# A change to a kernel

A Trainium2 kernel in Tile for eight cores. Each change is traced through the code before it is run; then its result is given, and at the end why.

## The inputs

From the reference program:

~~~python
kernel_name = 'mk_seq_postln_d1_jaxref_r4_96a1fb'
_drawn_inputs = setup_float32
def setup_float32(seed: int=0):
    np.random.seed(seed)
    _w = jnp.asarray
    def _L0_attn_setup():
        import jax, jax.numpy as jnp
        import numpy as np
        B, T, D, H = (4, 512, 256, 16)
        HD = D // H
        NEG = -np.finfo(np.float32).max
        key = jax.random.key(0)
        ks = jax.random.split(key, 9)
        s = 1.0 / np.sqrt(D)
        return {'x': jax.random.normal(ks[0], (B, T, D), jnp.float32), 'wq': jax.random.normal(ks[1], (D, D), jnp.float32) * s, 'bq': jax.random.normal(ks[2], (D,), jnp.float32) * 0.02, 'wk': jax.random.normal(ks[3], (D, D), jnp.float32) * s, 'bk': jax.random.normal(ks[4], (D,), jnp.float32) * 0.02, 'wv': jax.random.normal(ks[5], (D, D), jnp.float32) * s, 'bv': jax.random.normal(ks[6], (D,), jnp.float32) * 0.02, 'wo': jax.random.normal(ks[7], (D, D), jnp.float32) * s, 'bo': jax.random.normal(ks[8], (D,), jnp.float32) * 0.02}
    _L0_attn_in = _L0_attn_setup()
    def _L0_ffn_setup():
        import jax, jax.numpy as jnp
        import numpy as np
        D_MODEL = 256
        D_FF = 1024
        NUM_EXPERTS = 8
        B, N = (16, 256)
        key = jax.random.key(0)
        ks = jax.random.split(key, 7)
        s_in = 1.0 / np.sqrt(D_MODEL)
        s_ff = 1.0 / np.sqrt(D_FF)
        return {'x': jax.random.normal(ks[0], (B, N, D_MODEL), dtype=jnp.float32), 'Wr': jax.random.uniform(ks[1], (D_MODEL, NUM_EXPERTS), jnp.float32, -s_in, s_in), 'br': jax.random.uniform(ks[2], (NUM_EXPERTS,), jnp.float32, -s_in, s_in), 'W1': jax.random.uniform(ks[3], (NUM_EXPERTS, D_MODEL, D_FF), jnp.float32, -s_in, s_in), 'b1': jax.random.uniform(ks[4], (NUM_EXPERTS, D_FF), jnp.float32, -s_in, s_in), 'W2': jax.random.uniform(ks[5], (NUM_EXPERTS, D_FF, D_MODEL), jnp.float32, -s_ff, s_ff), 'b2': jax.random.uniform(ks[6], (NUM_EXPERTS, D_MODEL), jnp.float32, -s_ff, s_ff)}
    _L0_ffn_in = _L0_ffn_setup()
    _d = {'L0_attn_x': _L0_attn_in['x'], 'L0_attn_wq': _L0_attn_in['wq'], 'L0_attn_bq': _L0_attn_in['bq'], 'L0_attn_wk': _L0_attn_in['wk'], 'L0_attn_bk': _L0_attn_in['bk'], 'L0_attn_wv': _L0_attn_in['wv'], 'L0_attn_bv': _L0_attn_in['bv'], 'L0_attn_wo': _L0_attn_in['wo'], 'L0_attn_bo': _L0_attn_in['bo'], 'L0_ffn_Wr': _L0_ffn_in['Wr'], 'L0_ffn_br': _L0_ffn_in['br'], 'L0_ffn_W1': _L0_ffn_in['W1'], 'L0_ffn_b1': _L0_ffn_in['b1'], 'L0_ffn_W2': _L0_ffn_in['W2'], 'L0_ffn_b2': _L0_ffn_in['b2']}
    _x0 = _d['L0_attn_x']
    _d['L0_attn_x'] = jax.random.normal(jax.random.fold_in(jax.random.key(0), 1), (4, 1024, 256), dtype=_x0.dtype)
    del _x0
    return _d
def setup_float32(seed=0):
    import zlib
    import numpy as np
    out = dict(_drawn_inputs(seed))
    spreads = {}
    factors = {'L0_attn_bq': 8.0,
     'L0_attn_bk': 64.0,
     'L0_attn_bo': 2.962,
     'L0_ffn_b1': 4.001,
     'L0_ffn_b2': 3.171,
     'L0_attn_bv': 2.737}
    for name, (base, spread) in spreads.items():
        noise = np.random.default_rng([zlib.crc32(name.encode()), seed]).standard_normal(out[name].shape)
        drawn = base * np.exp(spread * noise) if base else spread * noise
        out[name] = jnp.asarray(drawn.astype(out[name].dtype))
    for name, factor in factors.items():
        out[name] = (out[name] * factor).astype(out[name].dtype)
    return out
def setup_inputs():
    return {k: jnp.asarray(v).astype(jnp.bfloat16) for k, v in setup_float32(0).items()}
~~~

## The kernel

This version passes the check below. Lines that stand in the diff are not repeated here, as marked.

~~~python
import concourse.bass as bass
from concourse import mybir
from concourse.libnrt import get_dma_mask_from_physical, logical_to_physical_core_id, PhysicalAddress
from concourse.masks import make_identity
BF = mybir.dt.bfloat16
F32 = mybir.dt.float32
I32 = mybir.dt.int32
U32 = mybir.dt.uint32
ACT = mybir.ActivationFunctionType
ALU = mybir.AluOpType
ET = mybir.EngineType
EPS = 1e-5
GROUP = [list(range(8))]
def input_shard_spec():
    return {"L0_attn_x": (("core_a", "core_b"), None, None)}
def _route(arm, target):
    rp = logical_to_physical_core_id(target, arm.node_id_4)
    pa = PhysicalAddress.from_phys(rp, arm.node_id_4)
    return pa, get_dma_mask_from_physical(arm.pa.phys, rp)
def kernel(tc, ins, outs):
    nc = tc.nc
    out = outs[0]
    V, S, G, PE = nc.vector, nc.scalar, nc.gpsimd, nc.tensor
    x = ins["L0_attn_x"]
# ... lines 25 to 31 stand in the diff
        wo = sb.tile([128, 2, 256], BF, name="wo")
        brow = sb.tile([6, 128], BF, name="brow")
        b1row = sb.tile([64, 128], BF, name="b1row")
        bo = sb.tile([1, 256], BF, name="bo")
        b2 = sb.tile([1, 8, 256], BF, name="b2")
        br = sb.tile([1, 8], BF, name="br")
        wr = sb.tile([128, 2, 8], BF, name="wr")
# ... lines 39 to 53 stand in the diff
        nc.sync.dma_start(
            out=xo[:].rearrange("p n (o d) -> p n o d", o=1),
            in_=x[0].rearrange("(n p two) d -> p n two d", p=128, two=2)[:, :, bass.ds(par_sp, 1), :])
        nc.sync.dma_start(out=bo[:], in_=ins["L0_attn_bo"].rearrange("(o f) -> o f", o=1))
        nc.sync.dma_start(out=wr[:], in_=ins["L0_ffn_Wr"].rearrange("(k p) f -> p k f", p=128))
        nc.sync.dma_start(out=br[:], in_=ins["L0_ffn_br"].rearrange("(o f) -> o f", o=1))
        nc.sync.dma_start(out=b2[:], in_=ins["L0_ffn_b2"].rearrange("(o e) f -> o e f", o=1))
        nc.sync.dma_start(out=b1row[:], in_=ins["L0_ffn_b1"].rearrange("e (f p) -> (e f) p", p=128))
        for e in range(8):
            nc.sync.dma_start(out=w1[:, e], in_=ins["L0_ffn_W1"][e].rearrange("(k p) f -> p k f", p=128))
            nc.sync.dma_start(out=w2[:, e], in_=ins["L0_ffn_W2"][e].rearrange("(k p) f -> p k f", p=128))
# ... lines 65 to 70 stand in the diff
        qmask = sb.tile([128, 2], F32, name="qmask")
        V.memset(qmask[:], 1.0)
        for a in range(4):
            G.affine_select(out=qmask[32 * a:32 * a + 32, 0:1], in_=qmask[32 * a:32 * a + 32, 0:1], pattern=[[0, 1]],
                            compare_op=ALU.is_ge, fill=0.0, base=15, channel_multiplier=-1)
            G.affine_select(out=qmask[32 * a:32 * a + 32, 1:2], in_=qmask[32 * a:32 * a + 32, 1:2], pattern=[[0, 1]],
                            compare_op=ALU.is_ge, fill=0.0, base=-16, channel_multiplier=1)
        m2 = sb.tile([128, 2, 64], BF, name="m2")
        V.memset(m2[:], 1.0)
        for c in range(2):
            G.affine_select(out=m2[0:64, c], in_=m2[0:64, c], pattern=[[1, 64]], compare_op=ALU.is_ge, fill=0.0,
                            base=0, channel_multiplier=-1)
            G.affine_select(out=m2[64:128, c], in_=m2[64:128, c], pattern=[[1, 64]], compare_op=ALU.is_ge, fill=0.0,
                            base=-(1 - c), channel_multiplier=-1)
        par_g = G.partition_id() % 2
        mask = sb.tile([128, 2, 64], BF, name="mask")
        for r in range(2):
            G.tensor_copy(mask[:, r:r + 1, :], m2[:, bass.ds(par_g, 1), :])
        ones = sb.tile([128, 1], BF, name="ones")
# ... lines 90 to 95 stand in the diff
            pb = sb.tile([128, 2, 2, 1024], BF, name=f"pb{i}")
            V.memset(pb[:, :, :, 0:64], 0.0)
            pbuf.append(pb)
        va = []
        for t in range(4):
# ... lines 101 to 166 stand in the diff
            if t == 0:
                return [[(0, d), (1, d)]]
            if t == 1:
# ... lines 170 to 323 stand in the diff
            cc.wait_inc(cc.sems[4], 1, acquire=[rc[:]])
            tot = sb.tile([1, 8], F32, name="tot")
            V.tensor_add(tot[:], sc[:], rc[:])
            mx = sb.tile([1, 8], F32, name="mx")
            ix = sb.tile([1, 8], U32, name="ix")
            V.max(mx[:], tot[:])
# ... lines 330 to 359 stand in the diff
                for t in range(4):
                    if me:
                        pa, mk = _route(arm, root)
                        cc.remote_dma(ev_t[t][:, me], fin[t][:], remote_sem=cc.sems[t], pid=pa.pnc, routing_id=pa.rid,
                                      dma_engine_mask=mk)
                    else:
                        if t == 0:
                            cc.wait_entry_barrier(synchronizes=[e[:] for e in ev_t])
                        tot_inc = 0
                        for r in range(1, 8):
                            rp = logical_to_physical_core_id(root + r, arm.node_id_4)
                            tot_inc += bin(get_dma_mask_from_physical(rp, arm.pa.phys)).count("1")
                        cc.wait_inc(cc.sems[t], tot_inc, acquire=[ev_t[t][:]])
            for t in range(4):
# ... lines 374 to 383 stand in the diff
~~~

## The check

Each version is built for the chip and then run in the instruction-level simulator with its race detector on. The run must end, and the outputs must be finite and agree with the reference within bounds. A version can fail by a data race, a semaphore race, a deadlock, NaN or inf, wrong values, a read of memory that it has not written, or a refusal by the build. The simulator fills memory that was never written with NaN and refuses most reads of bytes that still belong to an earlier tile. Tile gives a tile its slot at its first write; tiles of one tag take their slots in the order in which the code first writes them, while other ready work may be reordered; a deadlock over slots is found when the kernel is built.

## Change 1, to the kernel above

~~~diff
--- before.py
+++ after.py
@@ -25,7 +25,6 @@
     with tc.sbuf_pool(name="sb", bufs=1) as sb, tc.sbuf_pool(name="wk", bufs=2) as wk, \
             tc.psum_pool(name="ps", bufs=1) as ps:
         xn = sb.tile([128, 8, 256], BF, name="xn")
-        xv = x[0].rearrange("(n p) d -> p n d", p=128)
         wq = sb.tile([128, 2, 256], BF, name="wq")
         wkk = sb.tile([128, 2, 256], BF, name="wkk")
         wv = sb.tile([128, 2, 256], BF, name="wv")
@@ -39,15 +38,17 @@
         xo = sb.tile([128, 4, 256], BF, name="xo")
         w1 = sb.tile([128, 8, 2, 1024], BF, name="w1")
         w2 = sb.tile([128, 8, 8, 256], BF, name="w2")
+        xv = x[0].rearrange("(n p) d -> p n d", p=128)
         def wview(nm):
             return ins[nm].rearrange("(k p) f -> p k f", p=128)
         nc.sync.dma_start(out=xn[:, 0:2], in_=xv[:, 0:2])
         S.dma_start(out=wkk[:], in_=wview("L0_attn_wk"))
         S.dma_start(out=wq[:], in_=wview("L0_attn_wq"))
         for i, nm in enumerate(("L0_attn_bq", "L0_attn_bk", "L0_attn_bv")):
-            nc.sync.dma_start(out=brow[2 * i:2 * i + 2, :], in_=ins[nm].rearrange("(m p) -> m p", p=128))
+            G.dma_start(out=brow[2 * i:2 * i + 2, :], in_=ins[nm].rearrange("(m p) -> m p", p=128))
+        nc.sync.dma_start(out=xn[:, 2:4], in_=xv[:, 2:4])
         nc.sync.dma_start(out=wv[:], in_=wview("L0_attn_wv"))
-        for t in range(1, 4):
+        for t in range(2, 4):
             nc.sync.dma_start(out=xn[:, 2 * t:2 * t + 2], in_=xv[:, 2 * t:2 * t + 2])
         par_sp = nc.sync.partition_id() % 2
         nc.sync.dma_start(out=wo[:], in_=wview("L0_attn_wo"))
@@ -65,6 +66,8 @@
         ident = sb.tile([128, 128], BF, name="ident")
         V.memset(ident[:], 0.0)
         make_identity(nc, ident[:], nomemset=True)
+        wz = sb.tile([128, 512], BF, name="wz")
+        V.memset(wz[:], 0.0)
         warm = sb.tile([1, 1], F32, name="warm")
         V.memset(warm[:], 0.0)
         S.activation(warm[:], warm[:], ACT.Exp)
@@ -90,6 +93,8 @@
         V.memset(ones[:], 1.0)
         onesr = sb.tile([1, 128], BF, name="onesr")
         V.memset(onesr[:], 1.0)
+        epst = sb.tile([128, 1], F32, name="epst")
+        V.memset(epst[:], EPS)
         NP = 4
         pbuf = []
         for i in range(NP):
@@ -101,66 +106,68 @@
             v_ = sb.tile([128, 2, 16, 17], BF, name=f"va{t}")
             V.memset(v_[:, :, :, 16:17], 1.0)
             va.append(v_)
+        rc = sb.tile([1, 8], F32, name="rc")
+        V.memset(rc[:], 0.0)
+        ev_t = [sb.tile([128, 8, 256], BF, name=f"every{t}") for t in range(4)]
+        wrf = sb.tile([128, 2, 8], F32, name="wrf")
+        brh = sb.tile([1, 8], F32, name="brh")
         par_pe = PE.partition_id() % 2
-        mbank = ps.tile([128, 2, 256], F32, name="mbank")
-        mcount = [0]
-        def misc(dt=F32):
-            h = mbank[:, mcount[0] % 2, :]
-            mcount[0] += 1
-            return h if dt == F32 else h.bitcast(BF)
+        def mi(dt=F32):
+            if dt == F32:
+                return ps.tile([128, 512], F32, name="mi", tag="mi", bufs=1)
+            return ps.tile([128, 1024], BF, name="mi", tag="mi", bufs=1)
+        def sct():
+            return ps.tile([128, 2, 512], F32, name="sc", tag="sc", bufs=3)
+        def obank():
+            return ps.tile([128, 512], F32, name="o", tag="o", bufs=1)
         bcol = sb.tile([128, 6], F32, name="bcol")
         xT = [sb.tile([128, 2, 2, 2, 64], BF, name=f"xT{t}") for t in range(4)]
         kT = [sb.tile([128, 2, 256], BF, name=f"kT{t}") for t in range(4)]
         qT = [sb.tile([128, 2, 2, 128], BF, name=f"qT{t}") for t in range(4)]
-        def chunk(t):
-            first = t == 0
-            p = misc(BF)
+        def ch_x(t, p, split=False):
             for kt in range(2):
                 for b in range(2):
-                    PE.transpose(p[:, (kt * 2 + b) * 128:(kt * 2 + b) * 128 + 128],
-                                 xn[:, 2 * t + b, kt * 128:kt * 128 + 128], ident[:])
+                    c = (kt * 2 + b) * 128
+                    PE.transpose(p[:, c:c + 128], xn[:, 2 * t + b, kt * 128:kt * 128 + 128], ident[:])
             for kt in range(2):
                 src = p[:, kt * 256:kt * 256 + 256].rearrange("p (b i two) -> p b two i", b=2, two=2)
-                if first and kt:
+                if split and kt:
                     S.copy(xT[t][:, kt], src)
                 else:
                     V.tensor_copy(xT[t][:, kt], src)
-            if first:
-                bp = misc(BF)
-                PE.transpose(bp[:, 0:6], brow[:], ident[0:6, 0:6])
-                V.tensor_copy(bcol[:], bp[:, 0:6])
-            pq = misc()
+        def ch_q(t, p):
             for m in range(2):
                 for kt in range(2):
-                    PE.matmul(pq[:, m * 128:m * 128 + 128], lhsT=wq[:, kt, m * 128:m * 128 + 128],
+                    PE.matmul(p[:, m * 128:m * 128 + 128], lhsT=wq[:, kt, m * 128:m * 128 + 128],
                               rhs=xT[t][:, kt, :, bass.ds(par_pe, 1), :].rearrange("p b o i -> p b (o i)"),
                               start=kt == 0, stop=kt == 1)
             for m in range(2):
-                for s in range(2):
-                    V.tensor_scalar(qT[t][:, m, s], pq[:, m * 128:m * 128 + 128], scalar1=bcol[:, m:m + 1],
-                                    scalar2=qmask[:, s:s + 1], op0=ALU.add, op1=ALU.mult)
+                V.scalar_tensor_tensor(
+                    qT[t][:, m], p[:, m * 128:m * 128 + 128].unsqueeze(1).to_broadcast([128, 2, 128]), bcol[:, m:m + 1],
+                    qmask[:].unsqueeze(2).to_broadcast([128, 2, 128]), op0=ALU.add, op1=ALU.mult)
+        def ch_k(t, p, act=False):
             for m in range(2):
-                pk = misc()
                 for kt in range(2):
-                    PE.matmul(pk[:, :], lhsT=wkk[:, kt, m * 128:m * 128 + 128],
+                    PE.matmul(p[:, m * 256:m * 256 + 256], lhsT=wkk[:, kt, m * 128:m * 128 + 128],
                               rhs=xT[t][:, kt].rearrange("p b two i -> p (b two i)"), start=kt == 0, stop=kt == 1)
-                if first:
-                    S.activation(kT[t][:, m], pk[:], ACT.Identity, bias=bcol[:, 2 + m:3 + m])
-                else:
-                    V.tensor_scalar(kT[t][:, m], pk[:], scalar1=bcol[:, 2 + m:3 + m], scalar2=None, op0=ALU.add)
+            if act:
+                for m in range(2):
+                    S.activation(kT[t][:, m], p[:, m * 256:m * 256 + 256], ACT.Identity, bias=bcol[:, 2 + m:3 + m])
+            else:
+                V.tensor_tensor(kT[t][:], p[:, 0:512].rearrange("p (m k) -> p m k", m=2),
+                                bcol[:, 2:4].unsqueeze(2).to_broadcast([128, 2, 256]), op=ALU.add)
+        def ch_v(t, p):
             for b in range(2):
-                pv = misc()
                 for kt in range(2):
-                    PE.matmul(pv[:, :], lhsT=xT[t][:, kt, b].rearrange("p two i -> p (two i)"), rhs=wv[:, kt],
-                              start=kt == 0, stop=kt == 1)
-                V.tensor_copy(va[t][:, b, :, 0:16], pv[:].rearrange("p (h d) -> p h d", h=16))
-        def kblk(k, m, rg):
-            return kT[k // 2][32 * rg:32 * rg + 32, m, (k % 2) * 128:(k % 2) * 128 + 128]
+                    PE.matmul(p[:, b * 256:b * 256 + 256], lhsT=xT[t][:, kt, b].rearrange("p two i -> p (two i)"),
+                              rhs=wv[:, kt], start=kt == 0, stop=kt == 1)
+            V.tensor_copy(va[t][:, :, :, 0:16], p[:, 0:512].rearrange("p (b h d) -> p b h d", b=2, h=16))
         def s_piece(dst, t, u, g, s, k):
             m, rg = u // 2, 2 * (u % 2) + g
             rows = slice(32 * rg, 32 * rg + 32)
             q = qT[t][rows, m, s, 64:128] if k == 2 * t + 1 else qT[t][rows, m, s, 0:128]
-            PE.matmul(dst, lhsT=kblk(k, m, rg), rhs=q, start=True, stop=True, tile_position=(32 * rg, 0))
+            PE.matmul(dst, lhsT=kT[k // 2][rows, m, (k % 2) * 128:(k % 2) * 128 + 128], rhs=q, start=True, stop=True,
+                      tile_position=(32 * rg, 0))
         def units(t):
             d = [2 * t + 1, 2 * t]
             rest = list(range(2 * t))
@@ -170,154 +177,213 @@
                 return [[(s, d + rest)] for s in range(2)]
             if t == 2:
                 return [[(0, d), (1, d)], [(0, rest)], [(1, rest)]]
-            return [[(s, d + rest[:2])] for s in range(2)] + [[(s, rest[2:])] for s in range(2)]
+            return [[(0, d + rest[:2])], [(0, rest[2:])], [(1, d + rest[:2])], [(1, rest[2:])]]
         def poff(t, k):
             return 64 if k == 2 * t + 1 else 128 if k == 2 * t else 256 + 128 * k
-        def quad(t, u, pb):
-            for un in units(t):
-                sp = ps.tile([128, 2, 512], F32, name="sc", tag="sc", bufs=3)
-                col = 0
-                segs = []
-                for s, blks in un:
-                    c0 = col
-                    for k in blks:
-                        w = 64 if k == 2 * t + 1 else 128
-                        for g in range(2):
-                            s_piece(sp[:, g, col:col + w], t, u, g, s, k)
-                        col += w
-                    segs.append((s, c0, col - c0, poff(t, blks[0])))
-                if len(segs) == 2:
-                    w, o = segs[0][2], segs[0][3]
-                    S.activation(pb[:, :, :, o:o + w], sp[:, :, 0:2 * w].rearrange("p g (s w) -> p g s w", s=2),
-                                 ACT.Exp, scale=0.25)
-                else:
-                    s, _, w, o = segs[0]
-                    S.activation(pb[:, :, s, o:o + w], sp[:, :, 0:w], ACT.Exp, scale=0.25)
-                if un[0][1][0] == 2 * t + 1:
-                    ss = [s for s, _ in un]
-                    tgt = pb[:, :, ss[0]:ss[-1] + 1, 64:192]
-                    n = len(ss)
-                    V.tensor_tensor(tgt, tgt, mask[:].rearrange("p a b -> p (a b)").unsqueeze(1).unsqueeze(1)
-                                    .to_broadcast([128, 2, n, 128]), op=ALU.mult)
-        def pv(t, u, pb, o):
-            m = u // 2
+        def unit(t, u, pb, un):
+            sp = sct()
+            col = 0
+            segs = []
+            for s, blks in un:
+                c0 = col
+                for k in blks:
+                    w = 64 if k == 2 * t + 1 else 128
+                    for g in range(2):
+                        s_piece(sp[:, g, col:col + w], t, u, g, s, k)
+                    col += w
+                segs.append((s, col - c0, poff(t, blks[0])))
+            s, w, o = segs[0]
+            n = len(segs)
+            if n == 2:
+                S.activation(pb[:, :, :, o:o + w], sp[:, :, 0:2 * w].rearrange("p g (s w) -> p g s w", s=2),
+                             ACT.Exp, scale=0.25)
+            else:
+                S.activation(pb[:, :, s, o:o + w], sp[:, :, 0:w], ACT.Exp, scale=0.25)
+            if un[0][1][0] == 2 * t + 1:
+                tgt = pb[:, :, s:s + n, 64:192]
+                V.tensor_tensor(tgt, tgt, mask[:].rearrange("p a b -> p (a b)").unsqueeze(1).unsqueeze(1)
+                                .to_broadcast([128, 2, n, 128]), op=ALU.mult)
+        def pv(t, u, s, pb, o):
             for g in range(2):
-                for s in range(2):
-                    h = 8 * m + 2 * (2 * (u % 2) + g) + s
-                    blks = [2 * t + 1, 2 * t] + list(range(2 * t))
-                    for i, k in enumerate(blks):
-                        off = 0 if k == 2 * t + 1 else poff(t, k)
-                        PE.matmul(o[:, h, :], lhsT=pb[:, g, s, off:off + 128], rhs=va[k // 2][:, k % 2, h, :],
-                                  start=i == 0, stop=i == len(blks) - 1)
+                h = 8 * (u // 2) + 2 * (2 * (u % 2) + g) + s
+                blks = [2 * t + 1, 2 * t] + list(range(2 * t))
+                for i, k in enumerate(blks):
+                    off = 0 if k == 2 * t + 1 else poff(t, k)
+                    PE.matmul(o[:, h, :], lhsT=pb[:, g, s, off:off + 128], rhs=va[k // 2][:, k % 2, h, :],
+                              start=i == 0, stop=i == len(blks) - 1)
         bop = sb.tile([1, 256], BF, name="bop")
         bvb = sb.tile([128, 2], BF, name="bvb")
         x1 = [sb.tile([128, 256], BF, name=f"x1_{t}") for t in range(4)]
-        x1T = [sb.tile([128, 2, 256], BF, name=f"x1T{t}") for t in range(2)]
+        x1T = sb.tile([128, 2, 512], BF, name="x1T")
         csum = sb.tile([128, 2, 4], F32, name="csum")
-        def rstd_dve(var, tag):
-            ve = wk.tile([128, 1], F32, name="ve", tag="ve" + tag)
+        b1T = sb.tile([128, 64], F32, name="b1T")
+        def rstd_dve(var):
+            nv = wk.tile([128, 1], F32, name="nv")
+            V.tensor_scalar(nv[:], var, scalar1=EPS, scalar2=-0.5, op0=ALU.add, op1=ALU.mult)
+            ve = wk.tile([128, 1], F32, name="ve")
             V.tensor_scalar(ve[:], var, scalar1=EPS, scalar2=None, op0=ALU.add)
-            y = wk.tile([128, 1], F32, name="y", tag="y" + tag)
-            V.tensor_scalar(y[:].bitcast(I32), ve[:].bitcast(I32), scalar1=1, scalar2=None,
-                            op0=ALU.logical_shift_right)
-            V.tensor_scalar(y[:].bitcast(I32), y[:].bitcast(I32), scalar1=-1, scalar2=0x5f3759df,
+            y = wk.tile([128, 1], F32, name="y")
+            V.tensor_scalar(y[:].bitcast(I32), ve[:].bitcast(I32), scalar1=-0.5, scalar2=float(0x5f3759df),
                             op0=ALU.mult, op1=ALU.add)
-            a = wk.tile([128, 1], F32, name="a", tag="a" + tag)
+            a = wk.tile([128, 1], F32, name="a")
             for _ in range(3):
-                V.scalar_tensor_tensor(a[:], y[:], ve[:], y[:], op0=ALU.mult, op1=ALU.mult)
-                V.tensor_scalar(a[:], a[:], scalar1=-0.5, scalar2=1.5, op0=ALU.mult, op1=ALU.add)
-                V.tensor_tensor(y[:], y[:], a[:], op=ALU.mult)
+                V.scalar_tensor_tensor(a[:], y[:], nv[:], y[:], op0=ALU.mult, op1=ALU.mult)
+                V.scalar_tensor_tensor(y[:], a[:], 1.5, y[:], op0=ALU.add, op1=ALU.mult)
             return y
-        def rstd_act(var, tag):
-            sd = wk.tile([128, 1], F32, name="sd", tag="sd" + tag)
+        def rstd_act(var):
+            sd = wk.tile([128, 1], F32, name="sd")
             S.activation(sd[:], var, ACT.Sqrt, bias=epst[:])
-            y = wk.tile([128, 1], F32, name="yy", tag="yy" + tag)
+            y = wk.tile([128, 1], F32, name="yy")
             V.reciprocal(y[:], sd[:])
             return y
-        epst = sb.tile([128, 1], F32, name="epst")
-        V.memset(epst[:], EPS)
-        def layernorm(dst, y_ps, tag, use_act):
-            st = wk.tile([128, 6], F32, name="st", tag="st" + tag)
+        def stats(y_ps):
+            st = wk.tile([128, 6], F32, name="st")
             V.bn_stats(out=st[:], in_=y_ps)
-            mv = wk.tile([128, 2], F32, name="mv", tag="mv" + tag)
+            mv = wk.tile([128, 2], F32, name="mv")
             V.bn_aggr(out=mv[:], in_=st[:])
-            r = rstd_act(mv[:, 1:2], tag) if use_act else rstd_dve(mv[:, 1:2], tag)
-            V.tensor_scalar(dst, y_ps, scalar1=mv[:, 0:1], scalar2=r[:], op0=ALU.subtract, op1=ALU.mult)
-        def post(t, o, last):
-            if t == 0:
-                pbo = misc()
-                V.tensor_copy(bvb[:], bcol[:, 4:6])
-                for kt in range(2):
-                    PE.matmul(pbo[0:1, :], lhsT=bvb[:, kt:kt + 1], rhs=wo[:, kt], start=kt == 0, stop=False)
-                PE.matmul(pbo[0:1, :], lhsT=ones[0:1, :], rhs=bo[:], start=False, stop=True)
-                V.tensor_copy(bop[:], pbo[0:1, :])
-            rec = wk.tile([128, 16], F32, name="rec", tag="rec")
+            return mv
+        def scale_shift(dst, src, mv, r):
+            V.tensor_scalar(dst, src, scalar1=mv[:, 0:1], scalar2=r[:], op0=ALU.subtract, op1=ALU.mult)
+        def p_bo():
+            p = mi()
+            for kt in range(2):
+                PE.matmul(p[0:1, 0:256], lhsT=bvb[:, kt:kt + 1], rhs=wo[:, kt], start=kt == 0, stop=False)
+            PE.matmul(p[0:1, 0:256], lhsT=ones[0:1, :], rhs=bo[:], start=False, stop=True)
+            V.tensor_copy(bop[:], p[0:1, 0:256])
+        def p_b1():
+            p = mi(BF)
+            PE.transpose(p[:, 0:64], b1row[:], ident[0:64, 0:64])
+            V.tensor_copy(b1T[:], p[:, 0:64])
+        at_ = {}
+        def p_norm(t, o):
+            rec = wk.tile([128, 16], F32, name="rec")
             V.reciprocal(rec[:], o[:, :, 16])
-            at = wk.tile([128, 16, 16], BF, name="at", tag="at")
+            at = wk.tile([128, 16, 16], BF, name="at")
             V.tensor_tensor(at[:], o[:, :, 0:16], rec[:].unsqueeze(2).to_broadcast([128, 16, 16]), op=ALU.mult)
-            pt = misc(BF)
-            for kt in range(2):
-                PE.transpose(pt[:, kt * 128:kt * 128 + 128], at[:, 8 * kt:8 * kt + 8, :].rearrange("p h d -> p (h d)"), ident[:])
-            aT = wk.tile([128, 2, 128], BF, name="aT", tag="aT")
-            V.tensor_copy(aT[:].rearrange("p a b -> p (a b)"), pt[:, 0:256])
-            y = misc()
-            PE.matmul(y[:, :], lhsT=ident[:], rhs=xo[:, t], start=True, stop=False)
-            PE.matmul(y[:, :], lhsT=onesr[:], rhs=bop[:], start=False, stop=False)
-            for kt in range(2):
-                PE.matmul(y[:, :], lhsT=aT[:, kt], rhs=wo[:, kt], start=False, stop=kt == 1)
-            layernorm(x1[t][:], y[:], "a", last)
-            pc = misc()
-            for kt in range(2):
-                PE.matmul(pc[:, kt:kt + 1], lhsT=x1[t][:, kt * 128:kt * 128 + 128], rhs=ones[:], start=True, stop=True)
-            V.tensor_copy(csum[:, :, t], pc[:, 0:2])
-            pt2 = misc(BF)
-            for kt in range(2):
-                PE.transpose(pt2[:, kt * 128:kt * 128 + 128], x1[t][:, kt * 128:kt * 128 + 128], ident[:])
-            dst = x1T[t // 2][:, :, (t % 2) * 128:(t % 2) * 128 + 128]
-            src = pt2[:, 0:256].rearrange("p (a b) -> p a b", a=2)
+            at_[t] = at
+        def p_at(t):
+            p = mi(BF)
+            at = at_[t]
+            for kt in range(2):
+                PE.transpose(p[:, kt * 128:kt * 128 + 128], at[:, 8 * kt:8 * kt + 8, :].rearrange("p h d -> p (h d)"),
+                             ident[:])
+            aT = wk.tile([128, 2, 128], BF, name="aT")
+            V.tensor_copy(aT[:].rearrange("p a b -> p (a b)"), p[:, 0:256])
+            at_[t] = aT
+        def p_y(t, last):
+            y = mi()
+            PE.matmul(y[:, 0:256], lhsT=ident[:], rhs=xo[:, t], start=True, stop=False)
+            PE.matmul(y[:, 0:256], lhsT=onesr[:], rhs=bop[:], start=False, stop=False)
+            for kt in range(2):
+                PE.matmul(y[:, 0:256], lhsT=at_[t][:, kt], rhs=wo[:, kt], start=False, stop=kt == 1)
             if last:
-                S.copy(dst, src)
+                mv = stats(y[:, 0:256])
+                scale_shift(x1[t][:], y[:, 0:256], mv, rstd_act(mv[:, 1:2]))
             else:
-                V.tensor_copy(dst, src)
+                ys = wk.tile([128, 256], F32, name="ys")
+                V.tensor_copy(ys[:], y[:, 0:256])
+                mv = stats(ys[:])
+                scale_shift(x1[t][:], ys[:], mv, rstd_dve(mv[:, 1:2]))
+        def p_c(t):
+            p = mi()
+            for kt in range(2):
+                PE.matmul(p[:, kt:kt + 1], lhsT=x1[t][:, kt * 128:kt * 128 + 128], rhs=ones[:], start=True, stop=True)
+            V.tensor_copy(csum[:, :, t], p[:, 0:2])
+        def p_xt(t, last):
+            p = mi(BF)
+            for kt in range(2):
+                PE.transpose(p[:, kt * 128:kt * 128 + 128], x1[t][:, kt * 128:kt * 128 + 128], ident[:])
+            dst = x1T[:, :, t * 128:t * 128 + 128]
+            src = p[:, 0:256].rearrange("p (a b) -> p a b", a=2)
+            (S.copy if last else V.tensor_copy)(dst, src)
         def main(cc):
             cc.wait_entry_barrier(synchronizes=[rc[:]] + [e[:] for e in ev_t])
-            chunk(0)
-            n = 0
-            pend = []
+            with tc.manual_schedule(engines={ET.PE, ET.Activation}):
+                attention()
+            G.tensor_copy(wrf[:], wr[:])
+            G.tensor_scalar(brh[:], br[:], scalar1=0.5, scalar2=None, op0=ALU.mult)
+            router(cc)
+        def attention():
+            wo_ = obank()
+            for _ in range(5):
+                PE.matmul(wo_[:], lhsT=ident[:], rhs=wz[:], start=True, stop=True)
+            A = sct()
+            ch_x(0, A[:, 0].bitcast(BF), split=True)
+            bp = A[:, 1].bitcast(BF)
+            PE.transpose(bp[:, 0:6], brow[:], ident[0:6, 0:6])
+            V.tensor_copy(bcol[:], bp[:, 0:6])
+            B = sct()
+            ch_q(0, B[:, 0])
+            ch_k(0, B[:, 1], act=True)
+            ch_x(1, mi(BF))
+            C = sct()
+            ch_v(0, C[:, 0])
+            ob = obank()
+            ch_k(1, ob)
+            G.tensor_copy(bvb[:], bcol[:, 4:6])
+            fill = [(0, lambda: ch_q(1, mi())), (1, lambda: ch_v(1, mi())), (2, p_bo)]
+            for t, st in ((2, 4), (3, 12)):
+                for j, f in enumerate((lambda p, t=t: ch_x(t, p), lambda p, t=t: ch_q(t, p), lambda p, t=t: ch_k(t, p),
+                                       lambda p, t=t: ch_v(t, p))):
+                    fill.append((st + j, (lambda f=f, j=j: f(mi(BF if j == 0 else F32)))))
+            fill.append((26, p_b1))
+            pvs = []
+            n = q = 0
             for t in range(4):
-                o = ps.tile([128, 16, 17], F32, name="o", tag="o", bufs=1)
+                o = [None]
                 for u in range(4):
-                    pb = pbuf[n % NP]
-                    quad(t, u, pb)
-                    if u == 0 and t < 3:
-                        chunk(t + 1)
-                    pend.append((t, u, pb, o))
-                    if len(pend) > 1:
-                        a = pend.pop(0)
-                        pv(*a)
-                        if a[1] == 3:
-                            post(a[0], a[3], False)
-                    n += 1
-            a = pend.pop(0)
-            pv(*a)
-            sq = sb.tile([1, 1], F32, name="sq")
-            S.activation(sq[:], pbuf[(n - 1) % NP][0:1, 0, 0, 512:513], ACT.Sqrt)
-            post(3, a[3], True)
-            b1T = sb.tile([128, 64], F32, name="b1T")
-            pb1 = misc(BF)
-            PE.transpose(pb1[:, 0:64], b1row[:], ident[0:64, 0:64])
-            V.tensor_copy(b1T[:], pb1[:, 0:64])
-            wrf = sb.tile([128, 2, 8], F32, name="wrf")
-            V.tensor_copy(wrf[:], wr[:])
-            brh = sb.tile([1, 8], F32, name="brh")
-            V.tensor_scalar(brh[:], br[:], scalar1=0.5, scalar2=None, op0=ALU.mult)
+                    pb = pbuf[q % NP]
+                    q += 1
+                    us = units(t)
+                    for i, un in enumerate(us):
+                        unit(t, u, pb, un)
+                        ready = n + 3
+                        if i == len(us) - 1 or (t == 3 and i == 1) or (t == 2 and i == 1):
+                            both = t == 0
+                            for s in ((0, 1) if both else (0,) if i != len(us) - 1 else (1,)):
+                                pvs.append((ready, t, u, s, pb, o))
+                        if t == 1 and i == 0:
+                            pvs.append((ready, t, u, 0, pb, o))
+                        fill.sort(key=lambda z: z[0])
+                        if fill and fill[0][0] <= n:
+                            fill.pop(0)[1]()
+                        while pvs and pvs[0][0] <= n:
+                            run_pv(pvs.pop(0), fill, n)
+                        n += 1
+            while fill:
+                fill.pop(0)[1]()
+            while pvs:
+                run_pv(pvs.pop(0), None, n)
+        def run_pv(item, fill, n):
+            _, t, u, s, pb, o = item
+            if o[0] is None:
+                o[0] = obank()
+            ov = o[0][:, 0:272].rearrange("p (h d) -> p h d", h=16)
+            pv(t, u, s, pb, ov)
+            if u == 3 and s == 1:
+                if t == 3:
+                    sq = sb.tile([1, 1], F32, name="sq")
+                    S.activation(sq[:], pb[0:1, 0, 1, 1023:1024], ACT.Sqrt)
+                p_norm(t, ov)
+                if t < 3:
+                    fill += [(n + 2, lambda: p_at(t)), (n + 3, lambda: p_y(t, False)), (n + 7, lambda: p_c(t)),
+                             (n + 8, lambda: p_xt(t, False))]
+                else:
+                    p_at(3)
+                    p_y(3, True)
+                    p_c(3)
+                    p_xt(3, True)
+        def router(cc):
             rs = sb.tile([128, 2], F32, name="rs")
             V.tensor_reduce(rs[:], csum[:], axis=mybir.AxisListType.X, op=ALU.add)
-            pr = misc()
+            pr = obank()
             for kt in range(2):
                 PE.matmul(pr[0:1, 0:8], lhsT=rs[:, kt:kt + 1], rhs=wrf[:, kt], start=kt == 0, stop=kt == 1)
             sc = sb.tile([1, 8], F32, name="scr")
             V.scalar_tensor_tensor(sc[:], pr[0:1, 0:8], 1.0 / 1024.0, brh[:], op0=ALU.mult, op1=ALU.add)
+            wp = mi()
+            for _ in range(10):
+                PE.matmul(wp[:], lhsT=ident[:], rhs=x1T[:, 0], start=True, stop=True)
             for arm in tc.SwitchCoreId([ET.Pool], n=128):
                 pa, _ = _route(arm, arm.logical ^ 1)
                 cc.remote_dma(rc[:], sc[:], remote_sem=cc.sems[4], pid=pa.pnc, routing_id=pa.rid, dma_engine_mask=0x1)
@@ -330,30 +396,33 @@
             V.max_index(ix[:], mx[:], tot[:])
             ev = nc.values_load(ix[0:1, 0:1], engines=[ET.PE, ET.Activation, ET.DVE], min_val=0, max_val=7,
                                 skip_runtime_bounds_check_because="max_index over eight scores is in 0..7")
+            with tc.manual_schedule(engines={ET.PE, ET.Activation, ET.DVE}):
+                ffn(cc, ev)
+        def ffn(cc, ev):
             fin = [sb.tile([128, 256], BF, name=f"fin{t}") for t in range(4)]
             b1v = b1T[:].rearrange("p (e f) -> p e f", e=8)
-            for hf in range(2):
-                hT = wk.tile([128, 8, 256], BF, name="hT", tag="hT")
+            hT = [sb.tile([128, 512], BF, name=f"hT{f}") for f in range(8)]
+            for f in range(8):
+                if f % 2 == 0:
+                    ph = sct()
+                for kt in range(2):
+                    PE.matmul(ph[:, f % 2], lhsT=w1[:, bass.ds(ev, 1), kt, f * 128:f * 128 + 128].rearrange("p o f -> p (o f)"),
+                              rhs=x1T[:, kt], start=kt == 0, stop=kt == 1)
+                if f % 2 == 0:
+                    S.activation(hT[f][:], ph[:, f % 2], ACT.Relu, bias=b1v[:, bass.ds(ev, 1), f])
+                else:
+                    V.tensor_scalar(hT[f][:], ph[:, f % 2], scalar1=b1v[:, bass.ds(ev, 1), f], scalar2=0.0,
+                                    op0=ALU.add, op1=ALU.max)
+            ys = [mi()[:, 0:256], obank()[:, 0:256]] + [sct()[:, 0, 0:256] for _ in range(2)]
+            for t in range(4):
+                yy = ys[t]
+                PE.matmul(yy, lhsT=ident[:], rhs=x1[t][:], start=True, stop=False)
+                PE.matmul(yy, lhsT=onesr[:], rhs=b2[:, bass.ds(ev, 1), :].rearrange("p o f -> p (o f)"), start=False, stop=False)
                 for f in range(8):
-                    ph = misc()
-                    for kt in range(2):
-                        PE.matmul(ph[:, :], lhsT=w1[:, bass.ds(ev, 1), kt, f * 128:f * 128 + 128].rearrange("p o f -> p (o f)"),
-                                  rhs=x1T[hf][:, kt], start=kt == 0, stop=kt == 1)
-                    if f % 2:
-                        S.activation(hT[:, f], ph[:], ACT.Relu, bias=b1v[:, bass.ds(ev, 1), f])
-                    else:
-                        V.tensor_scalar(hT[:, f], ph[:], scalar1=b1v[:, bass.ds(ev, 1), f], scalar2=0.0,
-                                        op0=ALU.add, op1=ALU.max)
-                for tt in range(2):
-                    t = 2 * hf + tt
-                    y = ps.tile([128, 2, 512], F32, name="sc", tag="sc", bufs=3)
-                    yy = y[:, 0, 0:256]
-                    PE.matmul(yy, lhsT=ident[:], rhs=x1[t][:], start=True, stop=False)
-                    PE.matmul(yy, lhsT=onesr[:], rhs=b2[:, bass.ds(ev, 1), :].rearrange("p o f -> p (o f)"), start=False, stop=False)
-                    for f in range(8):
-                        PE.matmul(yy, lhsT=hT[:, f, tt * 128:tt * 128 + 128],
-                                  rhs=w2[:, bass.ds(ev, 1), f, :].rearrange("p o f -> p (o f)"), start=False, stop=f == 7)
-                    layernorm(fin[t][:], yy, "b", True)
+                    PE.matmul(yy, lhsT=hT[f][:, t * 128:t * 128 + 128],
+                              rhs=w2[:, bass.ds(ev, 1), f, :].rearrange("p o f -> p (o f)"), start=False, stop=f == 7)
+                mv = stats(yy)
+                scale_shift(fin[t][:], yy, mv, rstd_act(mv[:, 1:2]))
             for arm in tc.SwitchCoreId([ET.Pool], n=128):
                 me = arm.logical % 8
                 root = arm.logical - me
@@ -374,10 +443,5 @@
                 V.tensor_copy(ev_t[t][:, 0], fin[t][:])
                 nc.sync.dma_start(out=out[:, 256 * t:256 * t + 256, :].rearrange("b (i two) d -> i b (two d)", two=2),
                                   in_=ev_t[t][:].rearrange("p (b c) d -> p b (c d)", b=4))
-        rc = sb.tile([1, 8], F32, name="rc")
-        V.memset(rc[:], 0.0)
-        ev_t = [sb.tile([128, 8, 256], BF, name=f"every{t}") for t in range(4)]
-        for t in range(4):
-            G.memset(ev_t[t][:], 0.0)
         with tc.collective(replica_groups=GROUP, shared_outs=[rc[:]] + [e[:] for e in ev_t], sems=5) as cc:
             main(cc)
~~~

### Trace

1. Hunks in order.
   - (a) The `xv` line moves. The `brow` loads go to the Pool queue. `xn` chunk 1 loads earlier and the loop becomes `range(2, 4)`.
   - (b) `wz` [128,512] BF is added, zeroed.
   - (c) `epst` moves up.
   - (d) `rc`, `ev_t`, `wrf`, `brh` move up. `mbank` becomes tag `mi` (1 buffer), beside `sc` (3) and `o` (1).
   - (e) `chunk` splits into `ch_x/q/k/v`. `units`, `quad` and `pv` are recut.
   - (f) `post` splits into `p_*` pieces, and `rstd_dve` is rewritten.
   - (g) A fill list and a `pvs` list appear, under `manual_schedule`.
   - (h) The router moves `wrf` and `brh` work to Pool and adds warm matmuls.
   - (i) The FFN runs with N=512, eight `hT` tiles and four `ys` PSUM tiles.
   - (j) The tail deletes `for t in range(4): G.memset(ev_t[t][:], 0.0)`.

2. Loads. `xn` pieces are 0:2, 2:4, then t=2 gives 4:6 and t=3 gives 6:8, so all eight blocks arrive. `brow` rows 0:2, 2:4, 4:6 come from Pool DMAs with no cast, and `PE.transpose(bp[:, 0:6], brow[:], ident[0:6, 0:6])` depends on them through Tile. `xv` is defined before its first use.

3. PSUM space. `mi` takes 2 KiB in both dtypes (512×4, 1024×2), `sc` takes 3×4 KiB, `o` takes 2 KiB. That is 1+6+1 = 8 banks, exactly full. SBUF grows by roughly `wz` 1 KiB and `ys` 2×1 KiB, and `hT` stays at 8 KiB in all; growth is small.

4. Does one `start` damage another group in a bank? In `ch_k`, m=0 runs kt=0,1 to its stop before m=1 starts at column 256. Clearing the bits leaves data in place, as the Trainium skill's PSUM page states, and m=0 adds nothing further. `ch_q`, `ch_v`, `p_c` and the sixteen head regions of `pv` have the same order. In `p_bo` and `p_y` one group owns the bank. No fault.

5. Operand legality in `ch_q`: in0 is PSUM [128,128] broadcast to [128,2,128], in1 is `qmask` [128,2,1] broadcast to [128,2,128] in SBUF, and the scalar is `bcol[:, m:m+1]`. That is one PSUM tensor input. `ch_k` adds PSUM [128,2,256] to broadcast `bcol[:, 2:4]`, also one. The new Pool operations read `bcol`, `wr`, `br`, all in SBUF.

6. Are score columns and `pb` offsets consistent? t=0: two segments of 192, written at 64:256. t=1: 64+128+256 = 448, at 64:512. t=2: 2×192, then rest of 512 at 256:768. t=3: 448 at 64:512, then rest[2:] with blks[0]=2, so `poff` = 512, width 512, ending at 1024. `pv` for k=2t+1 uses 0:128, with 0:64 zeroed by the memset. The `sq` read at s=1, column 1023 is written by t=3's last unit.

7. The `pvs` list. t=0 appends s=0,1 at i=0. t=1 appends s=0 at i=0 and s=1 at i=1. t=2 appends s=0 at i=1, after `(0, rest)`, and s=1 at i=2. t=3 appends s=0 at i=1 and s=1 at i=3. Each append follows the last exp it needs. Reuse of `pbuf[q % 4]` is tightest at t=0: quad 0 at n=0 has its pv popped at the end of n=3, and quad 4 starts at n=4. The reads are therefore traced before the overwrite.

8. The fill list. n=0 `ch_q(1)`, n=1 `ch_v(1)`, n=2 `p_bo`, n=4..7 chunk 2, from n=12 chunk 3. Units: t=1 covers n=4..11, t=2 12..23, t=3 24..39. So `qT[1]`, `kT[2]`, `va[3]` all precede use, even with the one-per-trip backlog around n=13. t=0's norm comes at n=6, with `p_at` at 8 and `p_y` at 9, after `bop`. t=2's norm at n=26 queues 28 to 34, before 40. Only t=3 u=3 items (ready 40 and 42) reach `run_pv(pvs.pop(0), None, n)`, so `fill +=` never meets None. The lambdas hold the call's own `t`.

9. Can `bufs=1` tags deadlock under program order on PE? `o`: the warm tile, `ob`, then t=0's at n=3, t=1's after t=0's `p_norm`, t=2's and t=3's likewise after the `p_norm` before them, `pr`, then `ys[1]`. Each earlier tile's last reader is traced before the next first write and needs nothing later. `mi` is filled and drained within each piece; `p_y` takes its tile after `p_at` has copied to `aT`. `sc` in the FFN: four `ph` then two `ys`. No cycle.

10. `rstd_dve`: `-0.5*int + 0x5f3759df` is done in fp32, rounding within about a hundred integer steps, far below the seed's own error. Then a = -0.5·ve·y² and y = (a+1.5)·y, three times. This converges as before.

11. FFN. `ph[:, f % 2]` alternates banks, with ACT on even and DVE on odd. `hT[f]` takes 512 columns from `x1T[:, kt]` [128,512], complete after `p_xt(3, True)`. `ys` groups accumulate one per bank. On DVE the program order is odd relus, then stats, then copies, each fed by PE, ACT or DVE work that is earlier. Good.

12. Now the deleted memset: who writes `ev_t[t]` on each core? The printed tail is `cc.remote_dma(ev_t[t][:, me], fin[t][:], ..., pid=pa.pnc` toward `root`, only under `if me`. With `me = arm.logical % 8`, cores 1..7 write into core 0's buffer. Core 0 receives slots 1..7 and waits with `cc.wait_inc(..., acquire=[ev_t[t][:]])`.

13. After the arms, line 373 is `for t in range(4):`, and the hunk at old line 374 begins with `V.tensor_copy(ev_t[t][:, 0], fin[t][:])`, then `nc.sync.dma_start(out=out..., in_=ev_t[t][:]...)`. Both lie outside `SwitchCoreId`, so every core runs them. Core 0 reads slot 0 from its own copy and 1..7 from arrivals: all written.

14. Core 3, t=0: its `remote_dma` lands on core 0, not locally. Locally only slot 0 is written. The output DMA then reads all eight slots, 4 KiB per partition, of which slots 1..7 (3.5 KiB) had the removed `G.memset` as their only writer. Could another line fill them? `shared_outs` and `wait_entry_barrier(synchronizes=...)` order the buffers; no printed line shows either writing bytes. `rc` keeps its memset; `ev_t` does not. So on cores 1..7 the read meets memory never written, which the simulator holds as NaN, and carries it to `out`.

15. Does it count? The passing code stored zeros there on those cores, so their `out` cannot be held to the reference values. But the check also names a read of memory that was not written, and the simulator runs all eight cores. How it treats a plain DMA of such bytes on a core whose output is unused is not printed; this is the remaining doubt.

16. Weighing: attention, scheduling, PSUM and FFN close. The one break is certain on every schedule: cores 1..7 read unwritten `ev_t` slots 1..7 in the output DMA. Forecast: failure as an uninitialised read, with NaN in those outputs as its other face, and a pass only if those cores' stores are not inspected.

Verdict before the run: it reads memory that it has not written, or goes out of bounds (chance of passing: 36 in 100).

### Result

The version read memory that it had not written, or went out of bounds.

~~~text
concourse.bass_interp.WorkerFailure: Worker process crashed during simulation: 2 (exit code 1), 3 (exit code 1), 4 (exit code 1)
Worker 2 raised RuntimeError: Attempt to read data for sbuf tensor every0_207 (id: 38) accessed memory that's partially uninitialized
(The other workers' errors are in this exception's `raised`, and on stderr.)
~~~

## Trying a fix

Step 14 found this fault. The named tensor `every0_207` is `ev_t[0]`; workers 2, 3 and 4 are cores whose own buffer receives only slot 0 before the output DMA. The deleted `G.memset` must return ahead of the collective, for all four tiles.

~~~diff
--- before.py
+++ after.py
@@ -444,4 +444,6 @@
                 nc.sync.dma_start(out=out[:, 256 * t:256 * t + 256, :].rearrange("b (i two) d -> i b (two d)", two=2),
                                   in_=ev_t[t][:].rearrange("p (b c) d -> p b (c d)", b=4))
+        for t in range(4):
+            G.memset(ev_t[t][:], 0.0)
         with tc.collective(replica_groups=GROUP, shared_outs=[rc[:]] + [e[:] for e in ev_t], sems=5) as cc:
             main(cc)
~~~

Each core now writes all eight slots of every `ev_t` tile before the collective opens, whose `shared_outs` names these tiles, so the zeros stay ordered before arrivals on core 0. No space or semaphore count changes. The Pool memsets precede the `bvb`, `wrf` and `brh` work without a cycle. The first run ended at the missing bytes, so a value or race fault elsewhere could still appear; the traced schedule and offsets make that unlikely. Chance of passing: 88 in 100.

The patched version passed the check.

The pass confirms that unwritten `ev_t` bytes were the fault and that none hid behind it; the patched version was not run on a chip. It cures the fault by taking back one deletion, so that part of the change is given up. "must return" is too strong: keeping the output DMA to core 0, the core that gathers, would also remove the read. Core 0 needs no zeros, since its slots all get data.

## Why change 1 failed

The rule comes from the message: a plain DMA may not read partially uninitialised SBUF bytes, even on a core whose output holds no gathered result. Before the change, the memset ahead of the collective protected the output DMA, which every core runs after the switch.

On a chip, cores 1 to 7 would store leftover bytes where the kernel before the change stored zeros, and core 0 would be right; so only the checker objects (inferred, not run).

The trace in hindsight. The forecast was right, and steps 12 to 14 decided it. The end of step 14 did not come about: no NaN was carried to `out`, because the read itself was refused. Step 16's "NaN in those outputs as its other face" did not show for the same reason.

Step 15 left open how a plain DMA of such bytes is treated on a core whose output is unused. The message settles it: worker 2 was stopped by the read itself; workers 3 and 4 also exited with code 1, but their errors are not shown. Step 14 looked for other writers among the printed lines, and no line is missing, since every omitted range stands in the diff; "partially uninitialized" agrees with slot 0 alone being written. The patched version passed with the memset as the one line restored to its work, which bears this out.

To carry over. When a memset of a gather buffer is removed, check each core that does not receive the gather: if it still runs the full-buffer store, the memset may be the only writer of the slots that the core does not fill itself, and those slots need another write or the store must leave them out.
